# MetaFormer block: state-space mixer, then a routed mixture-of-experts feed-forward

A Trainium2 kernel in raw Bass, and a series of changes to it. Each change is traced through the code, then its result is given.

The kernel walks `NG` groups of four images; for each group a list of `FRONT` stages (normalisation, projection, convolution, mixing, gate, routing) feeds eight experts whose sum leaves through `pa` and `ost`. The function `run` gives most engines the same schedule: the whole front of group 0, then a `Fori` loop that interleaves the experts of group `i` with the front stages of group `i + 1`, then the experts of the last group. In the expert part the tensor engine fills `ph` and `pc`, the scalar engine writes `hid` with a Gelu, the vector engine multiplies `hid` by `pc` into `hw`, and the tensor engine accumulates `hw` into `pa`. The sync engine loads `xin` and stores `ost` by DMA. Ordering is by semaphores: plain ones for the set-up, and for the groups ones wrapped in `Count`, whose `at(g, k)` gives the value reached once group `g` has added `k`.

## The inputs

The reference program's inputs, by name, type and shape:

~~~text
x: float32 [16, 64, 16, 16]
L0_conv_W_in: float32 [296, 64]
L0_conv_conv_w: float32 [160, 1, 3, 3]
L0_conv_conv_b: float32 [160]
L0_conv_dt_bias: float32 [8]
L0_conv_A_log: float32 [8]
L0_conv_D: float32 [8]
L0_conv_ln_g: float32 [128]
L0_conv_ln_b: float32 [128]
L0_conv_W_out: float32 [64, 128]
L0_ffn_gate_w: float32 [64, 8]
L0_ffn_gate_b: float32 [8]
L0_ffn_W1: float32 [8, 64, 128]
L0_ffn_b1: float32 [8, 128]
L0_ffn_W2: float32 [8, 128, 64]
L0_ffn_b2: float32 [8, 64]
~~~

## The kernel

This version passes the check below. Parts that the changes do not touch are left out, as marked.

~~~python
import concourse.bass as bass
from concourse import mybir
from contextlib import ExitStack
class Count:
    def __init__(self, sem, per):
        self.sem, self.per = sem, per
    def at(self, g, k):
        return g * self.per + k
def metaformer_block(nc, x, W_in, conv_w, conv_b, dt_bias, A_log, D, ln_g, ln_b, W_out,
                     gate_w, gate_b, W1, b1, W2, b2, out):
    f32, f32r, bf16 = mybir.dt.float32, mybir.dt.float32r, mybir.dt.bfloat16
    ALU, ACT, AX = mybir.AluOpType, mybir.ActivationFunctionType, mybir.AxisListType
    B, C, HH, WW = x.shape
    DI = W_out.shape[1]
    NH = A_log.shape[0]
    HD = DI // NH
    NS = (conv_w.shape[0] - DI) // 2
    E, _, F = W1.shape
    L = HH * WW
    GI = 4
    NG = B // GI
    P = 128
    HT = 2 * L
    TJ = HT // P
    NT = 2 * TJ
    TAPS = 9
    PH, PW = HH + 2, WW + 2
    BC = 2 * NS
    OW = C + 1
    PARTS = 3
    x_v = x.rearrange("(g q b) c h w -> g q c b (h w)", q=2, b=2)
    out_v = out.rearrange("(g q b) c h w -> g q c b (h w)", q=2, b=2)
    cw_v = conv_w.rearrange("o a kh kw -> o (a kh kw)")
    def column(v):
        return v.rearrange("(n a) -> n a", a=1)
    def rows(v, n):
        return v.rearrange("(a n) -> a n", a=1).broadcast_to([n, v.shape[0]])
    ctx = ExitStack()
    with ctx:
        def sb(name, shape, dt=f32):
            return ctx.enter_context(nc.sbuf_tensor(name, shape, dt))
        def sem(name):
            return ctx.enter_context(nc.semaphore(name))
        def count(name, per):
            return Count(sem(name), per)
        ident = sb("ident", [P, P])
        identb = sb("identb", [P, P], bf16)
        wx_raw = sb("wx_raw", [P, C])
        wz_raw = sb("wz_raw", [P, C])
        wbd_raw = sb("wbd_raw", [2 * BC, 2, C])
        cw_x = sb("cw_x", [P, TAPS])
        cb_x = sb("cb_x", [P, 1])
        cw_bc = sb("cw_bc", [P, TAPS])
        cb_bc = sb("cb_bc", [P, 1])
        wo_raw = sb("wo_raw", [C, DI])
        lng = sb("lng", [C, DI])
        lnb = sb("lnb", [DI, 1])
        dskip = sb("dskip", [DI, 1])
        dtb = sb("dtb", [P, NH])
        alog = sb("alog", [P, NH])
        w1_raw = sb("w1_raw", [P, E, F])
        w2 = sb("w2", [F, E, C])
        b1_raw = sb("b1_raw", [E, F])
        b2_raw = sb("b2_raw", [PARTS * E, C])
        gw = sb("gw", [P, E])
        gb = sb("gb", [P, E])
        tapw = sb("tapw", [P, TAPS + 1, C])
        taps_h = sb("taps_h", [P, TAPS + 1, 2, C])
        taps_l = sb("taps_l", [P, TAPS + 1, 2, C])
        wT = sb("wT", [P, TAPS + 1, 2, DI], f32r)
        wbd = sb("wbd", [P, 2 * BC])
        wg = sb("wg", [C, DI])
        wgs = sb("wgs", [C, 1])
        wgc = sb("wgc", [C, DI])
        wo = sb("wo", [DI, OW])
        woT = sb("woT", [DI, C])
        lnbB = sb("lnbB", [DI, P])
        c0 = sb("c0", [P, C])
        expA = sb("expA", [P, NH])
        w1h = sb("w1h", [P, E, F], f32r)
        w1l = sb("w1l", [P, E, F], f32r)
        b1T = sb("b1T", [F, E])
        b2p = sb("b2p", [P, PARTS, C], bf16)
        b2f = sb("b2f", [PARTS * E, 2, C])
        selc = sb("selc", [P, 2, E])
        sel = sb("sel", [P, E, P], bf16)
# ... lines 87 to 124 left out
        x2 = sb("x2", [P, NT, C])
        fst = [sb(f"fst{q}", [P, HT], f32r) for q in range(2)]
        ones = sb("ones", [P, 1])
        lg = sb("lg", [P, NT, E])
        m1 = sb("m1", [P, NT])
        ld = sb("ld", [P, NT, E])
        th = sb("th", [P, NT, E])
        tn = sb("tn", [P, NT, E])
        td = sb("td", [P, NT, E])
        pe_ = sb("pe_", [P, NT, E])
        ps_ = sb("ps_", [P, NT])
        pr = sb("pr", [P, NT])
        k1 = sb("k1", [P, NT, E])
        kk = sb("kk", [P, NT])
        o1 = sb("o1", [P, NT, E])
        lg2 = sb("lg2", [P, NT, E])
        o2 = sb("o2", [P, NT, E])
        cw = sb("cw", [P, NT, E])
        cr = sb("cr", [P, 2, NT, E])
        cwp = sb("cwp", [P, NT, P], bf16)
        cwT = sb("cwT", [P, 2, HT], bf16)
        bst = [sb(f"bst{q}", [P, HT], f32r) for q in range(2)]
        bcw = sb("bcw", [P, 2, HT], bf16)
        bx2 = sb("bx2", [P, NT, C])
        hid = sb("hid", [P, 2, HT])
        hw = [sb(f"hw{k}", [P, 2, HT]) for k in range(2)]
        ost = sb("ost", [P, HT])
        pf = ctx.enter_context(nc.psum_tensor("pf", [P, 4, HT], f32))
        ph = [ctx.enter_context(nc.psum_tensor(f"ph{q}", [P, HT], f32)) for q in range(2)]
        pc = ctx.enter_context(nc.psum_tensor("pc", [P, HT], f32))
        pa = ctx.enter_context(nc.psum_tensor("pa", [P, HT], f32))
        d_proj = sem("d_proj")
        d_bc = sem("d_bc")
        d_mix = sem("d_mix")
        d_exp = sem("d_exp")
        MIX, CONV, EXP = 10, 1 + 2 * GI, 3 + PARTS
        i_pool = sem("i_pool")
        i_dve = sem("i_dve")
        i_pe = sem("i_pe")
        i_act = sem("i_act")
        x_in = count("x_in", 32)
        x_out = count("x_out", 32)
        turned = count("turned", 1)
        kept = count("kept", 1)
        xpc_in = count("xpc_in", 1)
        ln_dve = [count(f"ln{n}_dve", 4) for n in (1, 2)]
        ln_sq = [count(f"ln{n}_sqd", 1) for n in (1, 2)]
        ln_pool = [count(f"ln{n}_pool", 3) for n in (1, 2)]
        ln_high = [count(f"ln{n}_high", 1) for n in (1, 2)]
        split = [count(f"split{n}", 2) for n in (1, 2)]
        padded = [count(f"padded{q}", 1) for q in range(2)]
        bd = count("bd", 1)
        zx = count("zx", 4)
        zx_up = count("zx_up", 4)
        bcp_in = count("bcp_in", 1)
        dtc_in = count("dtc_in", 1)
        bc_conv = count("bc_conv", TAPS)
        bc_in = count("bc_in", 1)
        dtbc_t = count("dtbc_t", 2)
        dt_dve = count("dt_dve", 16)
        dt_exp = count("dt_exp", 1)
        bT_in = count("bT_in", 1)
        xs_t = count("xs_t", 2)
        v_in = count("v_in", 2)
        kv_ps = count("kv_ps", 1)
        kv_in = count("kv_in", GI)
        y_ps = count("y_ps", 2)
        y_dve = count("y_dve", 4)
        gsq_in = count("gsq_in", 2)
        o_ps = count("o_ps", 2)
        o_dve = count("o_dve", 6)
        o_pool = count("o_pool", 1)
        fst_in = [count(f"fst_in{q}", 1) for q in range(2)]
        gate_ps = count("gate_ps", 1)
        rt = count("rt", 26)
        rt_tanh = count("rt_tanh", 1)
        cw_t = count("cw_t", 1)
        cwT_in = count("cwT_in", 1)
        over = count("over", 4)
        first = count("first", 1)
        hid_ps = count("hid_ps", 2 * E)
        hid_in = count("hid_in", 2 * E)
        cwb = count("cwb", 2 * E)
        hw_in = count("hw_in", 2 * E)
        done = count("done", E)
        ost_in = count("ost_in", 1)
        FRONT = ["turn", "split1", "project", "mixT", "kv", "y", "o", "split2", "gate", "route"]
        BESIDE = [["turn"], ["split1"], ["project"], ["mixT", "kv"], ["y"], ["o"], ["split2"], ["gate", "route"]]
        def run(eng, front, begin, expert, end, once=None):
            for name in FRONT:
                front(name, 0)
                if name == "turn" and once:
                    once()
            end(None, 0)
            with eng.Fori(0, NG - 1) as i:
                begin(i)
                for e in range(E):
                    expert(e, i)
                    for name in BESIDE[e]:
                        front(name, i + 1)
                end(i, i + 1)
            begin(NG - 1)
            for e in range(E):
                expert(e, NG - 1)
            end(NG - 1, None)
        def later(eng, c, grp, k):
            if not (isinstance(grp, int) and grp == 0):
                eng.wait_ge(c.sem, c.at(grp - 1, k))
        def interior(t):
            return t[:, :, 1:1 + HH, 1:1 + WW]
        block = ctx.enter_context(nc.Block())
        @block.sync
        def _(sp):
            def load(grp):
                later(sp, turned, grp, 1)
                for q in range(2):
                    sp.dma_start(xin[C * q:C * q + C, :].rearrange("c (b l) -> c b l", b=2),
                                 x_v[grp, q]).then_inc(x_in.sem, 16)
            load(0)
            sp.dma_start(wx_raw[:], W_in[DI:2 * DI, :]).then_inc(d_proj, 16)
            sp.dma_start(cw_x[:], cw_v[0:DI, :]).then_inc(d_proj, 16)
            sp.dma_start(wz_raw[:], W_in[0:DI, :]).then_inc(d_proj, 16)
            sp.wait_ge(i_pool, 1)
            for r in range(2):
                sp.dma_start(wbd_raw[0:BC + NH, r, :], W_in[2 * DI:2 * DI + BC + NH, :]).then_inc(d_proj, 16)
            for r in range(2):
                sp.dma_start(w1_raw[C * r:C * r + C, :, :], W1.rearrange("e c f -> c e f")).then_inc(d_exp, 16)
            for r in range(PARTS):
                sp.dma_start(b2_raw[E * r:E * r + E, :], b2).then_inc(d_exp, 16)
            sp.dma_start(w2[:], W2.rearrange("e f c -> f e c")).then_inc(d_exp, 16)
            load(1)
            def store(grp):
                sp.wait_ge(ost_in.sem, ost_in.at(grp, 1))
                for q in range(2):
                    sp.dma_start(out_v[grp, q],
                                 ost[C * q:C * q + C, :].rearrange("c (b l) -> c b l", b=2)).then_inc(x_out.sem, 16)
            with sp.Fori(0, NG - 2) as i:
                load(i + 2)
                store(i)
            for grp in range(NG - 2, NG):
                store(grp)
            sp.wait_ge(x_out.sem, x_out.at(NG - 1, 32))
        @block.gpsimd
        def _(pool):
            pool.memset(wbd_raw[:], 0.0).then_inc(i_pool, 1)
            pool.memset(ident[:], 0.0).then_inc(i_pool, 1)
            pool.wait_ge(i_pool, 2)
            pool.affine_select(out=ident[:], in_=ident[:], compare_op=ALU.not_equal, fill=1.0, base=0,
                               pattern=[[-1, P]], channel_multiplier=1).then_inc(i_pool, 1)
            pool.memset(halves[:], -0.5).then_inc(i_pool, 1)
            pool.memset(pad[0][:].bitcast(f32), 0.0).then_inc(i_pool, 1)
            pool.memset(pad[1][:].bitcast(f32), 0.0).then_inc(i_pool, 1)
            pool.memset(bcp[:], 0.0).then_inc(i_pool, 1)
            pool.memset(bT[:], 0.0).then_inc(i_pool, 1)
            pool.memset(kv[:], 0.0).then_inc(i_pool, 1)
            pool.memset(cwp[:], 0.0).then_inc(i_pool, 1)
            pool.memset(b2p[:], 0.0).then_inc(i_pool, 1)
            pool.memset(ones[:], 1.0 / DI).then_inc(i_pool, 1)
            for e in range(E):
                pool.memset(rank[:, e:e + 1], float(E - e)).then_inc(i_pool, 1)
            pool.wait_ge(i_pool, 3)
            pool.tensor_copy(identb[:], ident[:]).then_inc(i_pool, 1)
            pool.wait_ge(i_pool, 21)
            def normalise(n, grp):
                t = ln[n]
                pool.wait_ge(ln_dve[n].sem, ln_dve[n].at(grp, 4))
                pool.tensor_tensor(t["r"][:], t["ve"][:], halves[:], ALU.pow).then_inc(ln_pool[n].sem, 1)
                pool.wait_ge(ln_pool[n].sem, ln_pool[n].at(grp, 1))
                pool.tensor_tensor(t["xn"][:], t["xc"][:], t["r"][:].unsqueeze(2).broadcast_to([P, NT, C]),
                                   ALU.mult).then_inc(ln_pool[n].sem, 1)
                pool.wait_ge(ln_high[n].sem, ln_high[n].at(grp, 1))
                pool.tensor_tensor(t["hl"][:, :, 1, :], t["xn"][:], t["hl"][:, :, 0, :],
                                   ALU.subtract).then_inc(ln_pool[n].sem, 1)
            def front(name, grp):
                if name == "turn":
                    normalise(0, grp)
                    pool.wait_ge(kept.sem, kept.at(grp, 1))
                    if isinstance(grp, int):
                        pool.wait_ge(i_act, 8)
                    later(pool, o_dve, grp, 6)
                    pool.tensor_tensor(xpc[:], xtok[:], c0[:].unsqueeze(1).broadcast_to([P, NT, C]),
                                       ALU.add).then_inc(xpc_in.sem, 1)
                elif name == "o":
                    pool.wait_ge(o_dve.sem, o_dve.at(grp, 4))
                    pool.tensor_tensor(gr[:], ge[:].rearrange("p j q -> p (j q)"), halves[:],
                                       ALU.pow).then_inc(o_pool.sem, 1)
                elif name == "split2":
                    normalise(1, grp)
            run(pool, front, lambda grp: None, lambda e, grp: None, lambda grp, nxt: None)
        @block.scalar
        def _(act):
            act.dma_start(wo_raw[:], W_out).then_inc(d_mix, 16)
            act.dma_start(lng[:], rows(ln_g, C)).then_inc(d_mix, 16)
            act.dma_start(lnb[:], column(ln_b)).then_inc(d_mix, 16)
            act.dma_start(dtb[:], rows(dt_bias, P)).then_inc(d_mix, 16)
            act.dma_start(dskip[:], column(D).unsqueeze(1).broadcast_to([NH, HD, 1])).then_inc(d_mix, 16)
            act.dma_start(gb[:], rows(gate_b, P)).then_inc(d_mix, 16)
            for r in range(2):
                act.dma_start(gw[C * r:C * r + C, :], gate_w).then_inc(d_mix, 16)
            act.dma_start(alog[:], rows(A_log, P)).then_inc(d_mix, 16)
            act.dma_start(b1_raw[:], b1).then_inc(d_mix, 16)
            act.dma_start(cb_x[:], column(conv_b)[0:DI, :]).then_inc(d_bc, 16)
            for i in range(GI):
                act.dma_start(cw_bc[BC * i:BC * i + BC, :], cw_v[DI:DI + BC, :]).then_inc(d_bc, 16)
                act.dma_start(cb_bc[BC * i:BC * i + BC, :], column(conv_b)[DI:DI + BC, :]).then_inc(d_bc, 16)
            act.wait_ge(i_pe, 2)
            act.activation(wT[:, 2:4, :, :].rearrange("p t s o -> p (t s o)"), pf[:, 1, :], ACT.Copy).then_inc(i_act, 1)
            act.wait_ge(i_pe, 4)
            act.activation(wT[:, 6:8, :, :].rearrange("p t s o -> p (t s o)"), pf[:, 3, :], ACT.Copy).then_inc(i_act, 1)
            act.wait_ge(i_pe, 6)
            act.activation(wbd[:], ph[0][:, 0:2 * BC], ACT.Copy).then_inc(i_act, 1)
            act.wait_ge(i_pe, 7)
            act.activation(wo[:, 0:C], ph[1][:, 0:C], ACT.Copy).then_inc(i_act, 1)
            act.activation(woT[:], ph[1][:, C:2 * C], ACT.Copy).then_inc(i_act, 1)
            act.activation(b1T[:], ph[1][:, 2 * C:2 * C + E], ACT.Copy).then_inc(i_act, 1)
            act.wait_ge(d_mix, 16 * MIX)
            act.activation(expA[:], alog[:], ACT.Exp).then_inc(i_act, 1)
            act.wait_ge(i_pe, 8)
            act.activation(c0[:], pc[:, 0:C], ACT.Copy).then_inc(i_act, 1)
            def square_and_high(n, grp):
                t = ln[n]
                act.wait_ge(ln_dve[n].sem, ln_dve[n].at(grp, 2))
                act.activation(t["sq"][:], t["xc"][:], ACT.Square).then_inc(ln_sq[n].sem, 1)
                act.wait_ge(ln_pool[n].sem, ln_pool[n].at(grp, 2))
                later(act, split[n], grp, 2)
                act.activation(t["hl"][:, :, 0, :].bitcast(f32r), t["xn"][:], ACT.Copy).then_inc(ln_high[n].sem, 1)
            def front(name, grp):
                if name == "turn":
                    act.wait_ge(turned.sem, turned.at(grp, 1))
                    later(act, xpc_in, grp, 1)
                    act.activation(xtok[:].rearrange("p t c -> p (t c)"), pf[:, 0, :], ACT.Copy).then_inc(kept.sem, 1)
                    square_and_high(0, grp)
                elif name == "split1":
# ... lines 358 to 385 left out
                elif name == "kv":
                    act.wait_ge(kv_ps.sem, kv_ps.at(grp, 1))
                    later(act, y_ps, grp, 2)
                    for i in range(GI):
                        r = slice(BC * i, BC * i + BC)
                        act.activation(kv[r, i, :], pf[r, 3, 0:DI], ACT.Copy).then_inc(kv_in.sem, 1)
                elif name == "y":
                    for q in range(2):
                        act.wait_ge(y_dve.sem, y_dve.at(grp, 2 * q + 2))
                        later(act, o_ps, grp, 2)
                        act.activation(gsq[:, q, :], g[:, q, :], ACT.Square).then_inc(gsq_in.sem, 1)
                elif name == "split2":
                    square_and_high(1, grp)
                    act.wait_ge(split[1].sem, split[1].at(grp, 1))
                    later(act, over, grp, 3)
                    act.activation(fst[0][:], pf[:, 0, :], ACT.Copy).then_inc(fst_in[0].sem, 1)
                elif name == "route":
                    act.wait_ge(rt.sem, rt.at(grp, 3))
                    act.activation(th[:], ld[:], ACT.Tanh, scale=0.5).then_inc(rt_tanh.sem, 1)
            def expert(e, grp):
                for q in range(2):
                    n = 2 * e + q + 1
                    act.wait_ge(hid_ps.sem, hid_ps.at(grp, n))
                    if n > 2:
                        act.wait_ge(hw_in.sem, hw_in.at(grp, n - 2))
                    else:
                        act.wait_ge(hw_in.sem, hw_in.at(grp, 0))
                    act.activation(hid[:, q, :], ph[q][:], ACT.Gelu, bias=b1T[:, e:e + 1]).then_inc(hid_in.sem, 1)
            def end(grp, nxt):
                if grp is not None:
                    act.wait_ge(done.sem, done.at(grp, E))
                    act.wait_ge(x_out.sem, x_out.at(grp, 0))
                    act.activation(ost[:], pa[:], ACT.Copy).then_inc(ost_in.sem, 1)
            def once():
                act.wait_ge(d_exp, 16 * EXP)
                act.activation(w1h[:], w1_raw[:], ACT.Copy).then_inc(i_act, 1)
            run(act, front, lambda grp: None, expert, end, once)
        @block.vector
        def _(dve):
            def bcast(t, n):
                return t.unsqueeze(2).broadcast_to([P, t.shape[1], n])
            dve.wait_ge(d_proj, 16 * 5)
            for t in range(TAPS):
                dve.tensor_scalar(tapw[:, t, :], wx_raw[:], cw_x[:, t:t + 1], None, ALU.mult).then_inc(i_dve, 1)
            dve.tensor_copy(tapw[:, TAPS, :], wz_raw[:]).then_inc(i_dve, 1)
            dve.wait_ge(i_dve, 10)
            for r in range(2):
                dve.tensor_copy(taps_h[:, :, r, :].bitcast(f32r), tapw[:]).then_inc(i_dve, 1)
            dve.wait_ge(i_dve, 12)
            for r in range(2):
                dve.tensor_tensor(taps_l[:, :, r, :], tapw[:], taps_h[:, :, r, :], ALU.subtract).then_inc(i_dve, 1)
            for n, bank in ((0, 0), (2, 2), (4, 0)):
                dve.wait_ge(i_pe, n + 1)
                dve.tensor_copy(wT[:, 2 * n:2 * n + 2, :, :].rearrange("p t s o -> p (t s o)"),
                                pf[:, bank, :]).then_inc(i_dve, 1)
            dve.wait_ge(d_mix, 16 * MIX)
            dve.tensor_tensor(wg[:], wo_raw[:], lng[:], ALU.mult).then_inc(i_dve, 1)
            dve.wait_ge(i_dve, 18)
            dve.reduce_sum(wgs[:], wg[:], axis=AX.X).then_inc(i_dve, 1)
            dve.wait_ge(i_dve, 19)
            dve.scalar_tensor_tensor(out=wgc[:], in0=wgs[:, 0:1].broadcast_to([C, DI]), scalar=-1.0 / DI,
                                     in1=wg[:], op0=ALU.mult, op1=ALU.add).then_inc(i_dve, 1)
            dve.tensor_copy(lnbB[:], lnb[:, 0:1].broadcast_to([DI, P])).then_inc(i_dve, 1)
            dve.memset(wo[:, C:OW], 1.0 / DI).then_inc(i_dve, 1)
            def statistics(n, grp, src):
                t, s = ln[n], ln_dve[n]
                dve.reduce_sum(t["s1"][:], src, axis=AX.X).then_inc(s.sem, 1)
                later(dve, ln_pool[n], grp, 2)
                dve.wait_ge(s.sem, s.at(grp, 1))
                dve.scalar_tensor_tensor(out=t["xc"][:], in0=bcast(t["s1"][:], C), scalar=-1.0 / C, in1=src,
                                         op0=ALU.mult, op1=ALU.add).then_inc(s.sem, 1)
                dve.wait_ge(ln_sq[n].sem, ln_sq[n].at(grp, 1))
                dve.reduce_sum(t["s2"][:], t["sq"][:], axis=AX.X).then_inc(s.sem, 1)
                dve.wait_ge(s.sem, s.at(grp, 3))
                dve.tensor_scalar(t["ve"][:], t["s2"][:], 1.0 / C, 1e-6 if n == 0 else 1e-5,
                                  ALU.mult, ALU.add).then_inc(s.sem, 1)
            def softplus(grp):
                c = dt_dve
                k = [2]
                def step(ins):
                    k[0] += 1
                    ins.then_inc(c.sem, 1)
                    dve.wait_ge(c.sem, c.at(grp, k[0]))
# ... lines 469 to 486 left out
            def route(grp):
                c = rt
                k = [0]
                def step(ins):
                    k[0] += 1
                    ins.then_inc(c.sem, 1)
                    dve.wait_ge(c.sem, c.at(grp, k[0]))
# ... lines 494 to 524 left out
                dve.tensor_copy(cwp[:, :, 2 * E:3 * E], cr[:, 1]).then_inc(c.sem, 1)
                assert k[0] + 1 == c.per
            def front(name, grp):
                if name == "turn":
# ... lines 529 to 584 left out
                elif name == "o":
                    dve.wait_ge(o_ps.sem, o_ps.at(grp, 2))
                    s = o_dve
                    def stat(a):
                        return pf[:, 2:4, a:a + (TJ - 1) * (OW if a < OW else 1) + 1:(OW if a < OW else 1)]\
                            .rearrange("p q j -> p j q")
                    dve.tensor_copy(gm[:], stat(C)).then_inc(s.sem, 1)
# ... lines 592 to 618 left out
                    dve.tensor_copy(cwT[:].rearrange("p q t -> p (q t)"), pf[:, 3, :].bitcast(bf16)).then_inc(cwT_in.sem, 1)
            def expert(e, grp):
                for q in range(2):
                    n = 2 * e + q + 1
                    dve.wait_ge(hid_in.sem, hid_in.at(grp, n))
                    dve.wait_ge(cwb.sem, cwb.at(grp, n))
                    dve.wait_ge(done.sem, done.at(grp, max(e - 1, 0)))
                    dve.tensor_tensor(hw[e % 2][:, q, :], hid[:, q, :], pc[:], ALU.mult).then_inc(hw_in.sem, 1)
            def end(grp, nxt):
                if nxt is not None:
                    if grp is not None:
                        dve.wait_ge(done.sem, done.at(grp, E))
                    for q in range(2):
                        dve.wait_ge(fst_in[q].sem, fst_in[q].at(nxt, 1))
                        dve.tensor_copy(bst[q][:], fst[q][:].bitcast(f32)).then_inc(over.sem, 1)
                    dve.wait_ge(cwT_in.sem, cwT_in.at(nxt, 1))
                    dve.tensor_copy(bcw[:], cwT[:]).then_inc(over.sem, 1)
                    dve.tensor_copy(bx2[:], x2[:]).then_inc(over.sem, 1)
            def once():
                dve.wait_ge(i_pool, 21)
                dve.tensor_tensor(selc[:, 0], ident[:, 0:E], ident[:, E:2 * E], ALU.add).then_inc(i_dve, 1)
                dve.wait_ge(i_dve, 23)
                dve.tensor_tensor(selc[:, 1], selc[:, 0], ident[:, 2 * E:3 * E], ALU.add).then_inc(i_dve, 1)
                dve.wait_ge(i_dve, 24)
                dve.tensor_copy(sel[:], selc[:, 1].unsqueeze(2).broadcast_to([P, E, P])).then_inc(i_dve, 1)
                dve.wait_ge(d_exp, 16 * EXP)
                dve.wait_ge(i_act, 9)
                dve.tensor_tensor(w1l[:], w1_raw[:], w1h[:].bitcast(f32), ALU.subtract).then_inc(i_dve, 1)
                R = PARTS * E
                dve.tensor_copy(b2p[0:R, 0, :], b2_raw[:]).then_inc(i_dve, 1)
                dve.wait_ge(i_dve, 27)
                dve.tensor_tensor(b2f[:, 0], b2_raw[:], b2p[0:R, 0, :], ALU.subtract).then_inc(i_dve, 1)
                dve.wait_ge(i_dve, 28)
                dve.tensor_copy(b2p[0:R, 1, :], b2f[:, 0]).then_inc(i_dve, 1)
                dve.wait_ge(i_dve, 29)
                dve.tensor_tensor(b2f[:, 1], b2f[:, 0], b2p[0:R, 1, :], ALU.subtract).then_inc(i_dve, 1)
                dve.wait_ge(i_dve, 30)
                dve.tensor_copy(b2p[0:R, 2, :], b2f[:, 1]).then_inc(i_dve, 1)
            run(dve, front, lambda grp: None, expert, end, once)
        @block.tensor
        def _(pe):
            pe.wait_ge(i_pool, 3)
            pe.wait_ge(i_dve, 14)
            for n in range(5):
                bank = n % 4
                if n == 4:
                    pe.wait_ge(i_dve, 15)
                for k in range(4):
                    t, part = 2 * n + k // 2, (taps_h, taps_l)[k % 2]
                    ins = pe.transpose(pf[:, bank, P * k:P * k + P], part[:, t].rearrange("p r c -> p (r c)"), ident[:])
                ins.then_inc(i_pe, 1)
            pe.transpose(ph[0][:, 0:2 * BC], wbd_raw[:].rearrange("o r c -> o (r c)"),
                         ident[0:2 * BC, 0:2 * BC]).then_inc(i_pe, 1)
            pe.wait_ge(i_dve, 20)
            pe.transpose(ph[1][:, 0:C], wgc[:], ident[0:C, 0:C])
            pe.transpose(ph[1][:, C:2 * C], wo_raw[:], ident[0:C, 0:C])
            pe.transpose(ph[1][:, 2 * C:2 * C + E], b1_raw[:], ident[0:E, 0:E]).then_inc(i_pe, 1)
            pe.wait_ge(i_dve, 22)
            pe.wait_ge(i_act, 5)
            pe.matmul(pc[:, 0:C], lnbB[:], woT[:], start=True, stop=True).then_inc(i_pe, 1)
            def front(name, grp):
                if name == "turn":
                    pe.wait_ge(x_in.sem, x_in.at(grp, 32))
                    if isinstance(grp, int):
                        pe.wait_ge(i_dve, 17)
                    later(pe, fst_in[0], grp, 1)
                    for j in range(TJ):
                        ins = pe.transpose(pf[:, 0, P * j:P * j + P], xin[:, P * j:P * j + P], ident[:])
                    ins.then_inc(turned.sem, 1)
                elif name in ("split1", "split2"):
                    n = 0 if name == "split1" else 1
                    bank = 1 - n
                    pe.wait_ge(ln_pool[n].sem, ln_pool[n].at(grp, 3))
                    if n == 0:
                        if isinstance(grp, int):
                            pe.wait_ge(i_act, 2)
                        later(pe, fst_in[1], grp, 1)
                        later(pe, rt, grp, 1)
                    for q in range(2):
                        for j in range(TJ):
                            ins = pe.transpose(pf[:, bank + q, P * j:P * j + P],
                                               ln[n]["hl"][:, 2 * j + q].rearrange("p r c -> p (r c)"), ident[:])
                        ins.then_inc(split[n].sem, 1)
# ... lines 702 to 777 left out
                elif name == "route":
                    pe.wait_ge(rt.sem, rt.at(grp, rt.per))
                    if isinstance(grp, int):
                        pe.wait_ge(i_pool, 21)
# ... lines 782 to 786 left out
            def begin(grp):
                pe.wait_ge(over.sem, over.at(grp, 4))
                pe.wait_ge(ost_in.sem, ost_in.at(grp, 0))
                for s in range(PARTS):
                    for q in range(2):
                        pe.matmul(pa[C * q:C * q + C, :], b2p[:, s, :], bcw[:, q, :], start=(s == 0), stop=False)
                for j in range(TJ):
                    for q in range(2):
                        pe.matmul(pa[C * q:C * q + C, P * j:P * j + P], bx2[:, 2 * j + q, :], ident[:],
                                  start=False, stop=False)
            def add(e, grp):
                for q in range(2):
                    pe.wait_ge(hw_in.sem, hw_in.at(grp, 2 * e + q + 1))
                for q in range(2):
                    ins = pe.matmul(pa[C * q:C * q + C, :], w2[:, e, :], hw[e % 2][:, q, :], start=False, stop=(e == E - 1))
                ins.then_inc(done.sem, 1)
            def expert(e, grp):
                for q in range(2):
                    n = 2 * e + q
                    pe.wait_ge(hid_in.sem, hid_in.at(grp, max(n - 1, 0)))
                    pe.matmul(ph[q][:], w1h[:, e, :], bst[q][:], start=True, stop=False)
                    pe.matmul(ph[q][:], w1l[:, e, :], bst[q][:], start=False, stop=True).then_inc(hid_ps.sem, 1)
                    if q == 1 and e > 0:
                        add(e - 1, grp)
                    pe.wait_ge(hw_in.sem, hw_in.at(grp, n))
                    pe.matmul(pc[:], sel[:, e, :], bcw[:, q, :], start=True, stop=True).then_inc(cwb.sem, 1)
                if e == E - 1:
                    add(e, grp)
            def end(grp, nxt):
                if grp is None:
                    pe.wait_ge(i_dve, 31)
                    pe.wait_ge(i_act, 9)
            run(pe, front, begin, expert, end)
_INS = ["x", "L0_conv_W_in", "L0_conv_conv_w", "L0_conv_conv_b", "L0_conv_dt_bias", "L0_conv_A_log", "L0_conv_D",
        "L0_conv_ln_g", "L0_conv_ln_b", "L0_conv_W_out", "L0_ffn_gate_w", "L0_ffn_gate_b", "L0_ffn_W1", "L0_ffn_b1",
        "L0_ffn_W2", "L0_ffn_b2"]
def kernel(**inputs):
# ... lines 824 to 829 left out
    for name in _INS:
        a = _np.ascontiguousarray(inputs[name])
        arrays[f"in_{name}_dram"] = a
        args.append(nc.dram_tensor(f"in_{name}_dram", a.shape, _mybir.dt.from_np(a.dtype), kind="ExternalInput").ap())
    shape = inputs["x"].shape
    out = nc.dram_tensor("out_0_dram", shape, _mybir.dt.float32, kind="ExternalOutput").ap()
    metaformer_block(nc, *args, out)
    r = _run(nc, [arrays], core_ids=[0])
    return r.results[0]["out_0_dram"]
~~~

## The check

Each version is built for the chip and then run in the instruction-level simulator with its race detector on. The run must end, and the outputs must be finite and agree with the reference within bounds. A version can fail by a data race (a PSUM bank conflict among them), a semaphore race, a deadlock, NaN or inf, wrong values, a read of memory that it has not written, or a refusal by the build. The simulator fills memory that was never written with NaN and refuses most reads of bytes that still belong to an earlier tile.

## Change 1, to the kernel above

~~~diff
--- before.py
+++ after.py
@@ -2,10 +2,10 @@
 from concourse import mybir
 from contextlib import ExitStack
 class Count:
-    def __init__(self, sem, per):
-        self.sem, self.per = sem, per
+    def __init__(self, sem, per, base=0):
+        self.sem, self.per, self.base = sem, per, base
     def at(self, g, k):
-        return g * self.per + k
+        return g * self.per + k + self.base
 def metaformer_block(nc, x, W_in, conv_w, conv_b, dt_bias, A_log, D, ln_g, ln_b, W_out,
                      gate_w, gate_b, W1, b1, W2, b2, out):
     f32, f32r, bf16 = mybir.dt.float32, mybir.dt.float32r, mybir.dt.bfloat16
@@ -41,8 +41,8 @@
             return ctx.enter_context(nc.sbuf_tensor(name, shape, dt))
         def sem(name):
             return ctx.enter_context(nc.semaphore(name))
-        def count(name, per):
-            return Count(sem(name), per)
+        def count(name, per, base=0):
+            return Count(sem(name), per, base)
         ident = sb("ident", [P, P])
         identb = sb("identb", [P, P], bf16)
         wx_raw = sb("wx_raw", [P, C])
@@ -163,7 +163,7 @@
         i_pe = sem("i_pe")
         i_act = sem("i_act")
         x_in = count("x_in", 32)
-        x_out = count("x_out", 32)
+        x_out = count("x_out", 32, 1)
         turned = count("turned", 1)
         kept = count("kept", 1)
         xpc_in = count("xpc_in", 1)
@@ -203,11 +203,11 @@
         over = count("over", 4)
         first = count("first", 1)
         hid_ps = count("hid_ps", 2 * E)
-        hid_in = count("hid_in", 2 * E)
+        hid_in = count("hid_in", 2 * E, 1)
         cwb = count("cwb", 2 * E)
-        hw_in = count("hw_in", 2 * E)
-        done = count("done", E)
-        ost_in = count("ost_in", 1)
+        hw_in = count("hw_in", 2 * E, 1)
+        done = count("done", E, 1)
+        ost_in = count("ost_in", 1, 1)
         FRONT = ["turn", "split1", "project", "mixT", "kv", "y", "o", "split2", "gate", "route"]
         BESIDE = [["turn"], ["split1"], ["project"], ["mixT", "kv"], ["y"], ["o"], ["split2"], ["gate", "route"]]
         def run(eng, front, begin, expert, end, once=None):
@@ -240,6 +240,7 @@
                 for q in range(2):
                     sp.dma_start(xin[C * q:C * q + C, :].rearrange("c (b l) -> c b l", b=2),
                                  x_v[grp, q]).then_inc(x_in.sem, 16)
+            sp.sem_inc(x_out.sem, 1)
             load(0)
             sp.dma_start(wx_raw[:], W_in[DI:2 * DI, :]).then_inc(d_proj, 16)
             sp.dma_start(cw_x[:], cw_v[0:DI, :]).then_inc(d_proj, 16)
@@ -313,6 +314,8 @@
             run(pool, front, lambda grp: None, lambda e, grp: None, lambda grp, nxt: None)
         @block.scalar
         def _(act):
+            act.sem_inc(hid_in.sem, 1)
+            act.sem_inc(ost_in.sem, 1)
             act.dma_start(wo_raw[:], W_out).then_inc(d_mix, 16)
             act.dma_start(lng[:], rows(ln_g, C)).then_inc(d_mix, 16)
             act.dma_start(lnb[:], column(ln_b)).then_inc(d_mix, 16)
@@ -424,6 +427,7 @@
         def _(dve):
             def bcast(t, n):
                 return t.unsqueeze(2).broadcast_to([P, t.shape[1], n])
+            dve.sem_inc(hw_in.sem, 1)
             dve.wait_ge(d_proj, 16 * 5)
             for t in range(TAPS):
                 dve.tensor_scalar(tapw[:, t, :], wx_raw[:], cw_x[:, t:t + 1], None, ALU.mult).then_inc(i_dve, 1)
@@ -657,6 +661,7 @@
             run(dve, front, lambda grp: None, expert, end, once)
         @block.tensor
         def _(pe):
+            pe.sem_inc(done.sem, 1)
             pe.wait_ge(i_pool, 3)
             pe.wait_ge(i_dve, 14)
             for n in range(5):
~~~

The change gives `Count` a `base`, sets it to 1 for `x_out`, `hid_in`, `hw_in`, `done` and `ost_in`, and has one engine raise each by 1 at its start. Two things are to be checked: whether every wait on these five semaphores takes the offset its `sem_inc` supplies, and whether `x_out` can hold that 1 beside the increments of 16 from the DMAs in `store`.

`at` now returns `g * self.per + k + self.base`, and every printed wait on the five semaphores calls it: `x_out` in the scalar `end` and at the sync close, `hid_in` and `hw_in` in the `expert` functions and `add`, `done` in `expert` and `end`, `ost_in` in `store` and `begin`. Each `sem_inc` is issued by the engine that makes the other increments, ahead of that engine's first wait. A threshold such as `hw_in.at(0, 0)`, now 1, therefore needs no result, and count and threshold rise together.

Two DMAs of 16 per `store` take `x_out` through 1, 33, 65. The Trainium skill's page "DMA: Bandwidth & Descriptors" says only a full 16 means landed, and wants a start at 0 with waits at multiples of 16; here start and thresholds carry the same 1. `x_out.at(grp, 0)` is 32·grp + 1, which needs every earlier increment. `store(grp)` waits for `ost_in.at(grp, 1)`, raised behind that wait, so no later DMA fills the count. The closing threshold, 32·NG + 1, is the full total.

Verdict: it passes the check.

Result: the version passed the check.

## Change 2, to the kernel above

~~~diff
--- before.py
+++ after.py
@@ -240,6 +240,7 @@
                 for q in range(2):
                     sp.dma_start(xin[C * q:C * q + C, :].rearrange("c (b l) -> c b l", b=2),
                                  x_v[grp, q]).then_inc(x_in.sem, 16)
+            sp.sem_inc(x_out.sem, 1)
             load(0)
             sp.dma_start(wx_raw[:], W_in[DI:2 * DI, :]).then_inc(d_proj, 16)
             sp.dma_start(cw_x[:], cw_v[0:DI, :]).then_inc(d_proj, 16)
~~~

The change has the sync engine raise `x_out` by 1 before `load(0)`, while every `x_out.at` value stays as it was. Two things are to be checked: whether the scalar engine's `x_out.at(grp, 0)` wait still guarantees that earlier stores have finished reading `ost`, and whether the final `x_out.at(NG - 1, 32)` wait still guarantees that the last stores have landed.

`store` sends two DMAs out of `ost`, each adding 16 to `x_out`, and the scalar `end` waits for `x_out.at(grp, 0)`, which is 32·grp, before `act.activation(ost[:], pa[:], ACT.Copy)` overwrites `ost`. With `sp.sem_inc(x_out.sem, 1)` in front, the count after `store(0)` ends at 1 + 32 = 33, not 32. For group 1 the threshold of 32 is met by the opening 1 and 31 of the 32 DMA increments.

The Trainium skill's page "DMA: Bandwidth & Descriptors" states that each SDMA engine's increment lands only after its data, and that only the full 16 means all has landed. One engine may thus still be moving rows of `ost` when the copy starts; the other wait there, on `done`, speaks only for `pa`.

The closing wait asks for 32·NG where completion is 32·NG + 1, so it too can pass one increment early. It stands behind `store(NG - 1)`, which needs an `ost_in` increment made after the scalar waits. The scalar wait of group 1 is therefore met first, as a semaphore race.

Verdict: it fails with a semaphore race.

Result: the version failed with a semaphore race.

~~~text
SemaphoreRace: Activation (I-469) waits for semaphore $109 x_out >= 32, which can be met part-way through SP (I-95) (incremented it to 17), SP (I-100) (incremented it to 33): on hardware the wait may pass before all of it has landed.
~~~

## Change 3, on top of change 1

~~~diff
--- before.py
+++ after.py
@@ -427,7 +427,6 @@
         def _(dve):
             def bcast(t, n):
                 return t.unsqueeze(2).broadcast_to([P, t.shape[1], n])
-            dve.sem_inc(hw_in.sem, 1)
             dve.wait_ge(d_proj, 16 * 5)
             for t in range(TAPS):
                 dve.tensor_scalar(tapw[:, t, :], wx_raw[:], cw_x[:, t:t + 1], None, ALU.mult).then_inc(i_dve, 1)
~~~

The change removes the vector engine's opening `sem_inc` on `hw_in`, whose `Count` keeps a base of 1. Two things are to be checked: whether the scalar engine's `hw_in.at(grp, 0)` wait in `expert` can be met before the vector engine's first multiply into `hw`, and whether the tensor engine's `hw_in` waits before the `pc` matmul and in `add` can all be reached.

In the scalar `expert(0, 0)` with `q` = 0, `n` is 1, so the branch taken waits for `hw_in.at(grp, 0)`, which is 0·16 + 0 + 1 = 1. `hw_in` has no opening increment left, so it stands at 0. Its only printed increments are those of the vector engine's multiplies into `hw`, the first of which waits for `hid_in.at(0, 1)` = 2. `hid_in` holds 1, from `act.sem_inc(hid_in.sem, 1)`. The second 1 comes from the Gelu, which sits behind the scalar engine's wait. Scalar waits for vector at 0 of 1, and vector waits for scalar at 1 of 2: the circle is closed.

The tensor engine passes `hid_in.at(0, 0)` = 1 and issues both `ph[0]` matmuls, then waits for `hw_in.at(0, 0)` = 1 before expert 0's first `pc` matmul. It parks there at 0 and never reaches `add`, whose first thresholds are 2 and 3. The `turn` stage of group 1 lies behind expert 0, so `turned` stays at 1 and the sync loop's `load(2)`, needing 2, parks as well. The program deadlocks in the first expert.

Verdict: it deadlocks.

Result: the version deadlocked.

~~~text
DeadlockException: Deadlock detected!
simulate(): machine quiescent with 13 timeline(s) still parked — deadlock:
  Core 0: DVE waits for ACT, ACT waits for DVE.
  The program has branches, so an instruction said to be still to come may never run.
  Core 0: DVE is stuck at I-753 (RegisterAlu, just before kernel.py:629): hid_in (Sem156) is 1 and must be >= 2. ACT I-288 (Activation, kernel.py:416) would add 1, but ACT is stuck at it; 31 more instructions would add to it.
  Core 0: ACT is stuck at I-288 (Activation, kernel.py:416): hw_in (Sem158) is 0 and must be >= 1. DVE I-760 (TensorTensor, kernel.py:629) would add 1, but comes 2 instructions after I-753, where DVE is stuck; 31 more instructions would add to it.
[cut]
~~~
